# A change to a kernel

A Trainium2 kernel in raw Bass. Each change is traced through the code before it is run; then its result is given, and at the end why.

## The inputs

From the reference program:

~~~python
kernel_name = 'mk_vit_tower_d1_tok_img768_r4_e5d518'
~~~

The reference program's inputs, by name, type and shape:

~~~text
x: float32 [16, 2, 128, 128]
L0_tok_proj_w: float32 [192, 512]
L0_tok_proj_b: float32 [192]
L0_tok_pos_emb: float32 [1, 64, 192]
L0_attn_in_proj_w: float32 [768, 192]
L0_attn_conv_w: float32 [384, 1, 4]
L0_attn_conv_b: float32 [384]
L0_attn_x_proj_w: float32 [80, 384]
L0_attn_dt_proj_w: float32 [384, 48]
L0_attn_dt_proj_b: float32 [384]
L0_attn_A_log: float32 [384, 16]
L0_attn_D: float32 [384]
L0_attn_out_proj_w: float32 [192, 384]
L0_attn_alpha: float32 [384]
L0_attn_feature_gating: float32 [384]
L0_ffn_gate_w: float32 [8, 192]
L0_ffn_w1: float32 [8, 512, 192]
L0_ffn_w2: float32 [8, 192, 512]
L0_ffn_w3: float32 [8, 512, 192]
L0_ffn_ws1: float32 [512, 192]
L0_ffn_ws2: float32 [192, 512]
L0_ffn_ws3: float32 [512, 192]
~~~

## The kernel

This version passes the check below. Parts that the changes do not touch are left out, as marked.

~~~python
import numpy as np
import concourse.bass as bass
import concourse.mybir as mybir
from concourse.alu_op_type import AluOpType as ALU
from contextlib import ExitStack
F32 = mybir.dt.float32
F32R = mybir.dt.float32r
I32 = mybir.dt.int32
U32 = mybir.dt.uint32
ACT = mybir.ActivationFunctionType
AX = mybir.AxisListType
B, C_IN, IMG, PATCH = 16, 2, 128, 16
S = (IMG // PATCH) ** 2
D = 192
DA, DB = 128, D - 128
# ... lines 16 to 18 left out
TT = T // 128
G = 2
# ... lines 21 to 23 left out
I = 384
# ... lines 25 to 43 left out
SLOT_TILES = (2 * T + E * 127) // 128
TILES = TT + SLOT_TILES
# ... lines 46 to 50 left out
def program(nc, xT_d, projT_d, projb_d, pos_d, inT_d, par_d, xpT_d, dtT_d, outT_d, gateT_d, w13T_d, w2T_d, out_d):
    ctx = ExitStack()
    with ctx:
# ... lines 54 to 143 left out
        ones = sb("ones", [128, 128])
        before = sb("before", [128, 128])
# ... lines 146 to 193 left out
        ps = ctx.enter_context(nc.psum_tensor("ps", [128, 8, 512], F32))
# ... lines 195 to 203 left out
        low_ok = sem("low_ok")
# ... lines 205 to 208 left out
        consts_ok = sem("consts_ok")
# ... lines 210 to 215 left out
        tail_x = [sem(f"tail_x{p}") for p in range(2)]
        xn_tr = sem("xn_tr")
# ... lines 218 to 261 left out
        op_mm = sem("op_mm")
        h1_ok = sem("h1_ok")
        zero_ok = sem("zero_ok")
        zero_st = sem("zero_st")
        ids_ok = sem("ids_ok")
        lg_mm = sem("lg_mm")
        lg_ok = sem("lg_ok")
        top_ok = sem("top_ok")
        lmax_ok = sem("lmax_ok")
        lexp_ok = sem("lexp_ok")
        mcum_ok = sem("mcum_ok")
        rank_mm = sem("rank_mm")
        pos_ok = sem("pos_ok")
        te_ok = sem("te_ok")
        scat_st = sem("scat_st")
        xs_ld = [sem(f"xs_ld{r}") for r in range(2)]
        xs_tr = sem("xs_tr")
        x_high_ok = sem("x_high_ok")
        x_low_ok = sem("x_low_ok")
        up_a = sem("up_a")
        up_c = sem("up_c")
        sa_ok = sem("sa_ok")
        hm_ok = sem("hm_ok")
        hm_tr = sem("hm_tr")
        hT_ok = sem("hT_ok")
        down_mm = sem("down_mm")
        ysb_ok = sem("ysb_ok")
        y_st = sem("y_st")
        info_ld = sem("info_ld")
        slots_ok = sem("slots_ok")
        token_ok = sem("token_ok")
        add_start = sem("add_start")
        spare_st = sem("spare_st")
        sum_st = sem("sum_st")
        def pair_bank(p):
            return ps[:, 2 * p + 1, 0:2 * D].rearrange("p (q d) -> p q d", q=2)
        def with_output_bank(t):
            return ps[:, FBANK if t % 2 else 5, 0:D] if t < TPG else pair_bank((t - TPG) // 2)[:, t % 2, :]
        ORDER = [(0, 0), (0, 1), (0, 2), (1, 0), (1, 1), (1, 2), (0, 3), (0, 4), (0, 5), (1, 3), (1, 4), (1, 5)]
        PROJ_BANK = [4, 5, 6, 7, 4, 5, 6, 5, 7, 4, 7, 4]
        YBANK, FBANK = 6, 7
        def of_unit(n):
            return n // (IC * SLICES), n // SLICES % IC, n % SLICES
        def unit_banks(n):
            return ps[:, 2 * (n % 2):2 * (n % 2) + 2, :]
        def summed_banks(z):
            return ps[:, 4 + z % 2, :]
        def stack_banks(z):
            return (5, 6) if z == 0 else (FBANK, 4 + z % 2)
        def half_stacked(z, half):
            return stacked[:, z % 2, :, 2 * half:2 * half + 2, :].rearrange("p j a c -> p j (a c)")
        def u_bank(z):
            return FBANK if z else 1
        def b_bank(g):
            return YBANK if g else 4
        def step_bank(g, i):
            return YBANK if g and i == 1 or i == 2 and not g else FBANK if g else 1 + i
        def yT(z):
            return xnT[:, z % 2, GT * (z // IC):GT * (z // IC + 1)]
        rows_v = rows_d.rearrange("(s p) d -> s p d", p=128)
# ... lines 322 to 335 stand in the diff
            if half == 0:
                act.activation(w13[:, e, 0, :], w13_raw[e][:, 0, :], ACT.Copy).then_inc(high_ok, 1)
                return
            slot = (ENDS.index(v) + 1) % STAGED
            if ENDS.index(v) >= STAGED:
                act.wait_ge(low_ok, ENDS[ENDS.index(v) - STAGED] + 1)
            act.activation(ends_high[DB:, slot, :], w13_raw[e][DB:, 1, :], ACT.Copy)
            act.activation(w13[0:DB, e, 2, :], w13_raw[e][0:DB, 1, :], ACT.Copy).then_inc(high_ok, 1)
        def low_part(eng, v):
            e, half = HALVES[v]
            eng.wait_ge(high_ok, v + 1)
            wait(eng, low_ok, v)
            rows, high = (slice(DB, 128), ends_high[DB:, (ENDS.index(v) + 1) % STAGED, :].bitcast(F32)) if half else (
                slice(0, 128), w13[:, e, 0, :].bitcast(F32))
            eng.tensor_tensor(w13[rows, e, 1 + half, :], w13_raw[e][rows, half, :], high,
                              ALU.subtract).then_inc(low_ok, 1)
        def wait(eng, signal, count):
            if not isinstance(count, int) or count > 0:
                eng.wait_ge(signal, count)
        def pair_x_bank(p):
            return FBANK if p else 4
        def pair_x(p):
            return (xnT[:, :, GT + 256 * p:GT + 256 * (p + 1)],
                    ps[:, pair_x_bank(p), :].rearrange("p (k n) -> p k n", k=2))
        def early_x(s):
            return xnT[:, :, 128 * s:128 * (s + 1)]
        def first_x(k):
            return ps[:, FBANK if k else 4, 0:256].rearrange("p (r n) -> p r n", r=2)
        block = ctx.enter_context(nc.Block())
        FIRST_STEP, CONVERTED = 1, 8
        LOOP_START = TT + 5
        assert (TILES - 2 - LOOP_START) % 2 == 0
        def stage_loop(eng, parts, last, behind):
            def step(s, r, ends):
                for lag, part in parts:
                    if not ends or 0 <= s + lag < TILES:
                        part(s + lag, (r + lag) % 2)
            for s in range(FIRST_STEP, LOOP_START):
                step(s, s % 2, True)
                behind(s)
            with eng.Fori(0, (TILES - 2 - LOOP_START) // 2) as j:
                for s in range(LOOP_START, LOOP_START + 2):
                    step(j * 2 + s, s % 2, False)
            for s in range(TILES - 2, last + 1):
                step(s, s % 2, True)
        @block.sync
        def _(sp):
            xT_v = xT_d.rearrange("(k p) t -> p k t", p=128)
            for t in range(TT):
                sp.dma_start(xT[:, :, 128 * t:128 * (t + 1)], xT_v[:, :, 128 * t:128 * (t + 1)]).then_inc(ld_x[t], 16)
            def load_half(v):
                e, half = HALVES[v]
                if half == 0:
                    sp.dma_start(w13_raw[e][:, 0, :], w13T_d[e, 0:DA, :]).then_inc(raw_ld[v], 16)
                else:
                    for rows in (slice(0, DB), slice(DB, 128)):
                        sp.dma_start(w13_raw[e][rows, 1, :], w13T_d[e, DA:D, :]).then_inc(raw_ld[v], 16)
            def store_c(g):
                sp.wait_ge(ssm_ok, g + 1)
                for h in range(2):
# ... lines 396 to 407 left out
            for z in range(0, SLOT_TILES, 4):
                end = min(z + 4, SLOT_TILES)
                sp.dma_start(rows_v[z:end].rearrange("s p d -> p s d"), zeros[:, 0:end - z, :]).then_inc(zero_st, 16)
# ... lines 411 to 427 left out
            for v in range(IN_SCAN):
# ... lines 429 to 468 left out
            def store_shared(first, end):
                sp.wait_ge(ysb_ok, end)
                sp.dma_start(sum_v[first:end].rearrange("s p d -> p s d"), h0[:, first:end, :]).then_inc(y_st, 16)
# ... lines 472 to 502 left out
        def inputs_of(eng, g, i):
            eng.wait_ge(dt_ok, IC * g + i + 1)
            end = dt[g][:, i, S - 1::S]
            eng.tensor_tensor(end, end, par[:, i, P_ALPHA:P_ALPHA + 1].to_broadcast([128, GB]), ALU.mult).then_inc(end_ok, 1)
# ... lines 507 to 509 left out
        def _(pool):
# ... lines 511 to 520 left out
            pool.affine_select(out=before[:, :], in_=before[:, :], compare_op=ALU.is_gt, fill=0.0, base=0,
                               pattern=[[1, 128]], channel_multiplier=-1).then_inc(consts_ok, 1)
            pool.memset(ones[:, :], 1.0).then_inc(consts_ok, 1)
            pool.iota(iota_i[:, :], pattern=[[1, SLOT_TILES]], base=0, channel_multiplier=0).then_inc(consts_ok, 1)
# ... lines 525 to 568 left out
            for v in range(IN_SCAN, BY_POOL - 1):
                low_part(pool, v)
            pool.wait_ge(low_ok, BY_POOL - 1)
            inverse_deviation(pool, chain, G + 1)
            pool.wait_ge(xn_ok, TPG * (G + 2))
            low_part(pool, BY_POOL - 1)
            pool.wait_ge(low_ok, BY_POOL)
# ... lines 576 to 596 left out
        def transposed_to_sbuf(act, n):
            g = n % G
            act.wait_ge(xn_tr, n + 1)
            banks, end = ((2, 3), DB) if n < G else ((4, FBANK), 128)
            act.activation(xnT[:, 0, g * GT:(g + 1) * GT], ps[:, banks[0], :], ACT.Copy).then_inc(xnT_ok, 1)
            act.activation(xnT[0:end, 1, g * GT:(g + 1) * GT], ps[0:end, banks[1], :], ACT.Copy).then_inc(xnT_ok, 1)
# ... lines 603 to 605 left out
        def _(act):
# ... lines 607 to 626 left out
            def projected(n):
                g, m = ORDER[n]
                act.wait_ge(in_mm, n + 1)
                if m < IC:
                    act.activation(hp[:, g, m, :, K - 1:],
                                   ps[:, PROJ_BANK[n], :].rearrange("p (b s) -> p b s", b=GB),
                                   ACT.Copy).then_inc(hidden_ok, 1)
                else:
                    act.activation(sg[:, g, m - IC, :], ps[:, PROJ_BANK[n], :],
                                   ACT.Copy if g else ACT.Silu).then_inc(hidden_ok, 1)
            def gate_ends(g):
                act.wait_ge(hidden_ok, 4 * IC + 1 if g else 3 * IC)
                for i in range(IC):
                    end = sg[:, g, i, S - 1::S]
                    last = act.activation(end, end, ACT.Copy, scale=par[:, i, P_FG:P_FG + 1])
# ... lines 642 to 656 left out
            def u_high_part(z):
                act.wait_ge(uT_mm, z + 1)
                act.activation(u_high[:, z % IC, :], ps[:, u_bank(z), :], ACT.Copy).then_inc(u_high_ok, 1)
            def u_low_copy(z):
                act.wait_ge(u_less_mm, z - IC)
                act.wait_ge(stack_mm, 2 * z)
                act.activation(u_low[:, :], ps[:, u_bank(z), :], ACT.Copy).then_inc(u_low_ok, 1)
            def u_stacked(z, half):
# ... lines 665 to 669 left out
                for k in range(2):
                    last = act.activation(half_stacked(z, half)[:, 2 * k:2 * k + 2, :],
                                          ps[:, stack_banks(z)[k], :].rearrange("p (j m) -> p j m", j=2), ACT.Copy)
# ... lines 673 to 691 left out
            def y_transposed(z):
# ... lines 693 to 695 left out
                act.activation(yT(z), summed_banks(z), ACT.Copy).then_inc(yT_ok, 1)
# ... lines 697 to 734 left out
            decays_of(4, lambda: u_stacked(2, 1))
            act.wait_ge(zero_st, 16 * -(-SLOT_TILES // 4))
            act.wait_ge(spare_st, 16)
            act.wait_ge(stack_mm, 2 * IC)
            dt_linear(1, 0)
            dt_softplus(1, slice(0, 1))
            for i in range(1, IC):
                dt_linear(1, i)
            dt_softplus(1, slice(1, IC))
            decays_of(5)
            y_transposed(1)
            u_high_part(3)
            decays_of(6, lambda: u_stacked(3, 0))
            u_stacked(3, 1)
            u_high_part(4)
            decays_of(7, lambda: u_low_copy(4))
            y_transposed(2)
            u_stacked(4, 0)
            decays_of(8, lambda: u_stacked(4, 1))
            projected(3 * IC)
            projected(3 * IC + 1)
            def gate_and_high():
                projected(3 * IC + 2)
                u_high_part(5)
            decays_of(9, gate_and_high)
            u_low_copy(5)
            y_transposed(3)
            u_stacked(5, 0)
            decays_of(10, lambda: u_stacked(5, 1))
            decays_of(11, lambda: y_transposed(4))
            act.wait_ge(hidden_ok, 4 * IC)
            act.activation(sg[:, 1, :, :], sg[:, 1, :, :], ACT.Silu).then_inc(hidden_ok, 1)
            gate_ends(1)
            for v in range(4):
                high_part(act, v)
            def x_high(s, r):
                wait(act, up_c, s - 1)
                if isinstance(s, int) and s < TT:
                    source = early_x(s)
                else:
                    act.wait_ge(xs_tr, s + (1 - TT))
                    source = ps[:, 4, 0:256].rearrange("p (k n) -> p k n", k=2)
                act.activation(xs_high[:, r, :, :], source, ACT.Copy).then_inc(x_high_ok, 1)
            def silu(s, r):
                act.wait_ge(up_a, s + 1)
                wait(act, hm_ok, s - 1)
                act.activation(sa[:, r, :], ps[:, r, :], ACT.Silu).then_inc(sa_ok, 1)
            def h_copy(s, r):
                act.wait_ge(hm_tr, s + 1)
                act.activation(hT[:, r, :, :], ps[:, 5, :].rearrange("p (c n) -> p c n", c=HC),
                               ACT.Copy).then_inc(hT_ok, 1)
            def behind(s):
                for v in converted_at(s):
                    high_part(act, v)
            y_transposed(G * IC - 1)
            act.wait_ge(xn_tr, G + 1)
            for k in range(2):
                act.activation(xs_high[:, :, k, :], first_x(k), ACT.Copy).then_inc(x_high_ok, 1)
            transposed_to_sbuf(act, G)
            for v in range(4, 6):
# ... lines 795 to 803 stand in the diff
            act.wait_ge(lmax_ok, 1)
            act.activation(sc[:, :, :], lg[:, :, :], ACT.Exp).then_inc(lexp_ok, 1)
            h_copy(0, 0)
            silu(1, 1)
            act.wait_ge(tail_x[1], 1)
            stage_loop(act, [(1, silu), (0, h_copy), (2, x_high)], TILES - 1, behind)
        @block.vector
        def _(dve):
            link = [0]
            def chain(ins):
                link[0] += 1
                ins.then_inc(dve_c, 1)
                dve.wait_ge(dve_c, link[0])
            def statistics(t, added):
                dve.wait_ge(added, t + 1)
                dve.bn_stats(stats[:, t, :], h0[:, t, :])
            def moments(g, added):
                tiles = range(TPG * g, TPG * (g + 1))
                dve.wait_ge(added, TPG * (g + 1))
                chain(dve.bn_stats(stats[:, tiles[-1], :], h0[:, tiles[-1], :]))
                for t in tiles:
                    last = dve.bn_aggr(mv[:, t, :], stats[:, t, :])
                last.then_inc(aggr_ok, 1)
            def summed_rows(g, add, added, last_norm=None):
                tiles = range(TPG * g, TPG * (g + 1))
                for t in tiles:
                    add(t)
                    if t > tiles[0]:
                        statistics(t - 1, added)
                    if last_norm and t == tiles[last_norm[1]]:
                        normed(last_norm[0])
                moments(g, added)
            def normed(n):
                dve.wait_ge(rstd_ok, n + 1)
                for t in range(TPG * (n % G), TPG * (n % G) + TPG):
                    dve.tensor_scalar(xn[:, t, 0:D], h0[:, t, :], mv[:, t, 0:1], rstd[:, t:t + 1],
                                      ALU.subtract, ALU.mult).then_inc(xn_ok, 1)
                    if n >= G and t % 2:
                        dve.wait_ge(xn_ok, TPG * n + t % TPG + 1)
                        dve.tensor_copy(xn[:, t - 1:t + 1, D:2 * DA], xn[:, t - 1:t + 1, DA:D]).then_inc(ends_ok, 1)
            dve.memset(hp[:, :, :, :, 0:K - 1].rearrange("p g i b s -> p (g i b) s"), 0.0).then_inc(pads_ok, 1)
            dve.wait_ge(ld_pos, 48)
            chain(dve.tensor_tensor(posb[:, :], posb[:, :], projb[:, :], ALU.add))
            dve.memset(decays[:, :, :, :, :, 0].rearrange("p r a b n -> p (r a b n)"), 0.0).then_inc(starts_ok, 1)
            def embedded(t):
                dve.wait_ge(patch_mm, t + 1)
                dve.tensor_tensor(h0[:, t, :], ps[:, t % 2, 0:D], posb[:, :], ALU.add).then_inc(h0_ok, 1)
            summed_rows(0, embedded, h0_ok)
            dve.wait_ge(consts_ok, 3)
            chain(dve.tensor_copy(iota[:, :], iota_i[:, :]))
            normed(0)
            summed_rows(1, embedded, h0_ok)
            normed(1)
            dve.tensor_scalar(steps[:, :], iota[:, 0:TT], 128.0, None, ALU.mult)
            dve.memset(msum[:, :, 0:1], 0.0)
            dve.tensor_scalar(same_expert[:, :, :], iota[:, 0:TT + 1].unsqueeze(1).to_broadcast([128, E, TT + 1]),
                              0.0, None, ALU.is_gt)
            dve.wait_ge(ld_par, 48)
            def scan_coefficients(g):
                dve.wait_ge(xp_mm, g + 1)
# ... lines 864 to 910 left out
            dve.wait_ge(xn_tr, G)
# ... lines 912 to 1063 left out
            def tile_counts():
# ... lines 1065 to 1072 left out
                chain(dve.tensor_tensor_scan(tend[:, :], ones[:, 0:E], ntile[:, :], 0.0, ALU.mult, ALU.add))
# ... lines 1074 to 1081 left out
                chain(dve.tensor_reduce(posf[:, :, :], hot[:, :, :, :], AX.X, ALU.add))
                dve.tensor_copy(pos_i[:, :, :], posf[:, :, :]).then_inc(pos_ok, 1)
            def tile_experts():
                chain(dve.tensor_tensor(tcmp[:, :, :], iota[:, :].unsqueeze(2).to_broadcast([128, SLOT_TILES, E]),
                                        tend[:, :].unsqueeze(1).to_broadcast([128, SLOT_TILES, E]), ALU.is_ge))
                chain(dve.tensor_reduce(tef[:, :], tcmp[:, :, :], AX.X, ALU.add))
                chain(dve.tensor_scalar(tef[:, :], tef[:, :], float(E - 1), None, ALU.min))
                dve.tensor_copy(te[:, :], tef[:, :]).then_inc(te_ok, 1)
            def slot_weights():
                dve.wait_ge(info_ld, 16)
                dve.tensor_copy(token[:, :], info[:, :, TOKEN - 2 * DA])
                for k, same in enumerate((ALU.is_equal, ALU.not_equal)):
                    last = dve.tensor_tensor(chosen[:, k, :], info[:, :, FIRST_EXPERT - 2 * DA], tef[:, :], same)
                chain(last)
                for k in range(2):
                    last = dve.tensor_tensor(chosen[:, k, :], chosen[:, k, :], info[:, :, WEIGHT + k - 2 * DA],
                                             ALU.mult)
                chain(last)
                dve.tensor_tensor(weight[:, :], chosen[:, 0, :], chosen[:, 1, :], ALU.add).then_inc(slots_ok, 1)
                dve.wait_ge(slots_ok, 1)
            def x_low(s, r):
                dve.wait_ge(x_high_ok, s + 1)
                if isinstance(s, int) and s < TT:
                    source = early_x(s)
                else:
                    source = ps[:, 4, 0:256].rearrange("p (k n) -> p k n", k=2)
                dve.tensor_tensor(xs_low[:, r, :, :], source, xs_high[:, r, :, :].bitcast(F32),
                                  ALU.subtract).then_inc(x_low_ok, 1)
            def gated(s, r):
                dve.wait_ge(up_c, s + 1)
                dve.wait_ge(sa_ok, s + 1)
                dve.tensor_tensor(hm[:, r, :], ps[:, 2 + r, :], sa[:, r, :], ALU.mult).then_inc(hm_ok, 1)
            def result(s, r):
                dve.wait_ge(down_mm, s + 1)
                if isinstance(s, int) and s < TT:
                    dve.tensor_tensor(h0[:, s, :], ps[:, 6 + r, 0:D], h0[:, s, :], ALU.add).then_inc(ysb_ok, 1)
                    return
                if not isinstance(s, int) or s >= TT + 2:
                    dve.wait_ge(sum_st, s * 16 + -16 * (TT + 1))
                n = slice(s - TT, s - TT + 1) if isinstance(s, int) else bass.ds(s + -TT, 1)
                dve.tensor_tensor(ysb[:, r, :], ps[:, 6 + r, 0:D], weight[:, n].to_broadcast([128, D]),
                                  ALU.mult).then_inc(ysb_ok, 1)
            def behind(s):
                if s == 1:
                    tile_experts()
                if s == TT - 1:
                    slot_weights()
                for v in low_at(s):
                    low_part(dve, v)
            gated_sum(G * IC - 2)
            normed(G)
            for v in range(IN_SCAN):
                low_part(dve, v)
            gated_sum(G * IC - 1)
            dve.wait_ge(cs_ok, UNITS - 1)
            dve.wait_ge(xnT_ok, 2 * (G + 1))
            dve.wait_ge(x_high_ok, 2)
            for k in range(2):
                dve.tensor_tensor(xs_low[:, :, k, :], first_x(k), xs_high[:, :, k, :].bitcast(F32),
                                  ALU.subtract).then_inc(x_low_ok, 1)
# ... lines 1142 to 1155 stand in the diff
            shifted_logits()
            one_hots()
            token_weights()
# ... lines 1159 to 1164 stand in the diff
        @block.tensor
        def _(pe):
            def transposes(n):
                g = n % G
                banks, end = ((2, 3), DB) if n < G else ((4, FBANK), 128)
                if n == 1:
                    pe.wait_ge(xnT_ok, 2)
                if n == G:
                    pe.wait_ge(yT_ok, G * IC - 1)
                    pe.wait_ge(h1_ok, TPG)
                for q in range(TPG):
                    pe.wait_ge(xn_ok, TPG * n + q + 1)
                    pe.transpose(ps[:, banks[0], 128 * q:128 * (q + 1)], xn[:, TPG * g + q, 0:DA], ident[:, :])
                if n >= G:
                    pe.wait_ge(ends_ok, 2)
                for q in range(TPG):
                    last = pe.transpose(ps[0:end, banks[1], 128 * q:128 * (q + 1)],
                                        xn[:, TPG * g + q, DA:DA + end], ident[:, :])
                last.then_inc(xn_tr, 1)
            def last_transposes(p):
                out = ps[:, pair_x_bank(p), :].rearrange("p (k q n) -> p k q n", k=2, q=2)
                for q in range(2):
                    t = TPG + 2 * p + q
                    pe.wait_ge(xn_ok, G * TPG + t + 1)
                    pe.transpose(out[:, 0, q, :], xn[:, t, 0:DA], ident[:, :])
                pe.wait_ge(ends_ok, p + 3)
                for q in range(2):
# ... lines 1192 to 1197 stand in the diff
                if t >= 2:
                    pe.wait_ge(h0_ok, t - 1)
                for k in range(PK):
                    last = pe.matmul(ps[:, t % 2, 0:D], xT[:, k, 128 * t:128 * (t + 1)], projT[:, k, :],
                                     start=(k == 0), stop=(k == PK - 1))
                last.then_inc(patch_mm, 1)
                if t == TPG + 1:
                    pe.wait_ge(ident_ok, 2)
                    transposes(0)
            PROJ_FREE = {4: 1, 5: 2, 7: 3}
            def project_first(n):
                g, m = ORDER[n]
                if n in PROJ_FREE:
                    pe.wait_ge(hidden_ok, PROJ_FREE[n])
                if n == 2 * IC:
                    pe.wait_ge(dt_lin, IC)
                if n == 2 * IC + 1:
                    pe.wait_ge(stacked_ok, 4)
                if n == 3 * IC:
                    pe.wait_ge(stacked_ok, 10)
                if n == 3 * IC + 2:
                    pe.wait_ge(hidden_ok, 3 * IC + 1)
                pe.matmul(ps[:, PROJ_BANK[n], :], inTa[:, 128 * m:128 * (m + 1)], xnT[:, 0, GT * g:GT * (g + 1)],
                          start=True, stop=False)
            def project_second(n):
                g, m = ORDER[n]
                pe.matmul(ps[:, PROJ_BANK[n], :], inTb[:, 128 * m:128 * (m + 1)], xnT[0:DB, 1, GT * g:GT * (g + 1)],
                          start=False, stop=True).then_inc(in_mm, 1)
            def project(n):
                project_first(n)
                project_second(n)
            def coefficients(g, i):
                if g and i == 0:
                    pe.wait_ge(hidden_ok, 2 * IC + 1)
                pe.wait_ge(h_ok, IC * g + i + 1)
                last = pe.matmul(ps[0:XP, YBANK if g else 0, :], xpT[:, i, :], hid[g][:, i, :],
                                 start=(i == 0), stop=(i == IC - 1))
                if i == IC - 1:
                    last.then_inc(xp_mm, 1)
            def b_transposes(g):
                pe.wait_ge(ssm_ok, g + 1)
                rows = slice(ROW_B, ROW_B + N)
                for q in range(TPG):
                    last = pe.transpose(ps[:, YBANK if g else 0, N * q:N * (q + 1)], ssm[rows, g, 128 * q:128 * (q + 1)],
                                        ident[rows, rows])
                last.then_inc(bt_mm, 1)
            def b_copies(g):
                pe.wait_ge(b_parts_ok, g + 1)
                pe.wait_ge(copies_ok, 10)
                if g:
                    pe.wait_ge(dt_lin, IC + 2)
                else:
                    pe.wait_ge(hidden_ok, 2 * IC)
                width = TPG * N
                for j in range(BLOCKS):
                    for part in range(2):
                        last = pe.matmul(ps[:, b_bank(g), width * j:width * (j + 1)],
                                         spread_b[:, j, BLOCK * (1 - part):BLOCK * (1 - part) + 128],
                                         b_parts[:, part, :], start=(part == 0), stop=(part == 1), skip_group_check=True)
# ... lines 1257 to 1263 left out
                        pe.wait_ge(dt_lin, IC + 1)
                elif i == 2:
                    pe.wait_ge(stacked_ok, 2)
                else:
                    pe.wait_ge(ssm_ok, 1)
                pe.matmul(ps[:, step_bank(g, i), :], dtT[:, 128 * i:128 * (i + 1)], ssm[0:R, g, :],
                          start=True, stop=True).then_inc(dt_mm, 1)
            def u_transposes(z):
                pe.wait_ge(u_ok, z + 1)
                if z == IC:
                    pe.wait_ge(dt_lin, IC * G)
                elif z == G * IC - 1:
                    pe.wait_ge(hidden_ok, 3 * IC + 2)
                elif z == 2:
                    pe.wait_ge(hidden_ok, 3 * IC)
                elif z:
                    pe.wait_ge(stacked_ok, 2 * z)
                for q in range(TPG):
                    last = pe.matmul(ps[:, u_bank(z), 128 * q:128 * (q + 1)], u[:, z % IC, 128 * q:128 * (q + 1)],
                                     ident[:, :], start=(q == 0), stop=True, is_transpose=True,
                                     skip_group_check=True)
                last.then_inc(uT_mm, 1)
            def u_less_high(z):
                pe.wait_ge(u_high_ok, z + 1)
                pe.wait_ge(diag_ok, 1)
                pe.matmul(ps[:, u_bank(z), :], minus[:, :], u_high[:, z % IC, :], start=False, stop=True,
                          skip_group_check=True).then_inc(u_less_mm, 1)
            def u_copies(z, half):
                if half:
                    pe.wait_ge(stacked_ok, 2 * z + 1)
                else:
                    pe.wait_ge(u_high_ok, z + 1)
                    pe.wait_ge(u_low_ok, z + 1)
                    if z == 0:
                        pe.wait_ge(hidden_ok, 2 * IC)
                    elif z == 1:
                        pe.wait_ge(stacked_ok, 2)
                    else:
                        pe.wait_ge(yT_ok, z - 1)
                tokens = slice(256 * half, 256 * (half + 1))
                for j in range(BLOCKS):
                    o = ps[:, stack_banks(z)[j // 2], 256 * (j % 2):256 * (j % 2 + 1)]
                    pe.matmul(o, spread_u[:, j, 2 * BLOCK:], u_high[:, z % IC, tokens], start=True, stop=False,
                              skip_group_check=True)
                    last = pe.matmul(o, spread_u[:, j, 0:128], u_low[:, tokens], start=False, stop=True,
                                     skip_group_check=True)
                last.then_inc(stack_mm, 1)
            pe.wait_ge(xnT_ok, 2)
            pe.wait_ge(ld_par, 48)
            for n in range(IC):
                project(n)
            transposes(1)
            pe.wait_ge(xnT_ok, 2 * G)
            for n in range(IC, 2 * IC):
                project(n)
            pe.wait_ge(ld_mid, 80)
            pe.wait_ge(h0_ok, TT)
            for i in range(IC):
                coefficients(0, i)
            time_step_product(0, 0)
# ... lines 1324 to 1331 stand in the diff
                    pe.wait_ge(scan_ok, n - 1)
                if s in (0, 2):
                    pe.wait_ge(stacked_ok, 2 * (IC * g + i) + 1 + s // 2)
                if i == 0:
                    if g:
                        pe.wait_ge(diag_dve, len(BUILT_BY_DVE) + s + 1)
                    elif s in BUILT_BY_POOL:
                        pe.wait_ge(diag_pool, BUILT_BY_POOL.index(s) + 1)
                    else:
                        pe.wait_ge(diag_dve, BUILT_BY_DVE.index(s) + 1)
                for j in range(BLOCKS):
                    for q in range(2):
                        rows = slice(64 * q, 64 * (q + 1))
                        last = pe.matmul(
                            unit_banks(n)[:, q, :].rearrange("p (n j t) -> p j n t", n=NH, j=BLOCKS)[:, j, :, :],
                            stacked[rows, (IC * g + i) % 2, j, s % TPG, :],
                            diagB[rows, s, j, :, :].rearrange("p n t -> p (n t)"),
                            start=True, stop=True, skip_group_check=True)
                last.then_inc(dbu_mm, 1)
            def summed(n):
                z, s = n // SLICES, n % SLICES
                pe.wait_ge(cs_ok, n + 1)
                if s == 0:
                    if z >= 2:
                        pe.wait_ge(yT_ok, z - 1)
                    elif z == 0:
                        pe.wait_ge(diag_dve, len(BUILT_BY_DVE))
                    if z == G * IC - 2:
                        pe.wait_ge(hidden_ok, 4 * IC)
                    if z == G * IC - 1:
                        pe.wait_ge(h1_ok, TPG - 1)
                t = s % TPG
                for c in range(NH):
                    last = pe.matmul(summed_banks(z)[:, 128 * t:128 * (t + 1)],
                                     states[:, n % SLOTS, 128 * c:128 * (c + 1)], ident[:, :],
                                     start=(s == 0 and c == 0), stop=True, is_transpose=True,
                                     skip_group_check=True)
                last.then_inc(nsum_mm, 1)
            def sum_bank_free(z):
                if z:
                    pe.wait_ge(y_ok, z)
                else:
                    pe.wait_ge(b_parts_ok, G)
                if z == 1:
                    pe.wait_ge(diag_dve, len(BUILT_BY_DVE) + SLICES)
            def time_order(z):
                pe.wait_ge(yT_ok, z + 1)
                for q in range(TPG):
                    last = pe.matmul(ps[:, YBANK, 128 * q:128 * (q + 1)], yT(z)[:, 128 * q:128 * (q + 1)], ident[:, :],
                                     start=(q == 0), stop=True, is_transpose=True, skip_group_check=True)
                last.then_inc(ysum_mm, 1)
            def output(t):
                if t == 0:
                    pe.wait_ge(y_ok, IC)
                    pe.wait_ge(stacked_ok, 2 * G * IC)
                    pe.wait_ge(yT_ok, IC + 1)
                if t >= 2:
                    pe.wait_ge(h1_ok, t - 1)
                for i in range(IC):
                    last = pe.matmul(with_output_bank(t), sg[:, 0, i, 128 * t:128 * (t + 1)], outT[:, i, :],
                                     start=(i == 0), stop=(i == IC - 1))
                last.then_inc(op_mm, 1)
            def pair_output(p, chunks):
                pe.wait_ge(y_ok, IC + chunks[-1] + 1)
                pe.wait_ge(scan_ok, UNITS - 1 + p)
                for q in range(2):
                    t = 2 * p + q
                    for i in chunks:
                        last = pe.matmul(with_output_bank(TPG + t), sg[:, 1, i, 128 * t:128 * (t + 1)], outT[:, i, :],
                                         start=(q == 0 and i == 0), stop=True, skip_group_check=True)
# ... lines 1402 to 1423 left out
                    project_second(2 * IC + (5, 7, 8).index(n))
                if n in (9, 10, 11):
                    coefficients(1, n - 9)
                if n == 12:
                    b_transposes(1)
                if n in (14, 27, 31, 40, 47):
                    sum_bank_free((14, 27, 31, 40, 47).index(n))
                    time_order((14, 27, 31, 40, 47).index(n))
                if n in (15, 16, 17):
                    time_step_product(1, n - 15)
                if n == 18:
                    b_copies(1)
                if n in (30, 32, 33):
                    project_first(3 * IC + (30, 32, 33).index(n))
                if n in (31, 33, 34):
                    project_second(3 * IC + (31, 33, 34).index(n))
                if n in (39, 40, 41, 42):
                    output(n - 39)
            def logits(g):
                if g == 0:
                    pe.wait_ge(xnT_ok, 2 * (G + 1))
                    pe.wait_ge(x_low_ok, 2)
                    pe.wait_ge(yT_ok, G * IC)
                for t in range(TPG * g, TPG * (g + 1)):
                    if g and t % 2 == 0:
                        pe.wait_ge(tail_x[(t - TPG) // 2], 1)
                    o = ps[:, 5 - g, (t - TPG * g) * E:(t - TPG * g + 1) * E]
                    pe.matmul(o, xnT[:, 0, 128 * t:128 * (t + 1)], gateTa[:, :], start=True, stop=False)
                    last = pe.matmul(o, xnT[0:DB, 1, 128 * t:128 * (t + 1)], gateTb[:, :], start=False, stop=True)
                last.then_inc(lg_mm, 1)
            def x_transposes(s, r):
                if isinstance(s, int) and s < TT:
                    return
                pe.wait_ge(xs_ld[r], s * 8 + (16 - 8 * r - 8 * TT))
                pe.wait_ge(x_low_ok, s)
                pe.transpose(ps[:, 4, 0:128], xs[:, r, 0:DA], ident[:, :])
                pe.transpose(ps[:, 4, 128:256], xs[:, r, DA:], ident[:, :]).then_inc(xs_tr, 1)
            def expert(weights, s):
                if isinstance(s, int) and s < TT:
                    return weights[:, 0]
                n = slice(s - TT, s - TT + 1) if isinstance(s, int) else bass.ds(s + -TT, 1)
                return weights[:, 1:E + 1][:, pe.value_load(te[0:1, n], min_val=0, max_val=E - 1)]
            def up_half(s, r, we, c):
                high, low = xs_high[:, r, :, :], xs_low[:, r, :, :]
                o = ps[:, 2 * c + r, :]
                wh, wl, ends = (we[:, k, c * HID:(c + 1) * HID] for k in range(3))
                pe.matmul(o, high[:, 0, :], wh, start=True, stop=False)
                pe.matmul(o, high[:, 0, :], wl, start=False, stop=False)
                pe.matmul(o, low[:, 0, :], wh, start=False, stop=False)
                pe.matmul(o, low[:, 0, :], wl, start=False, stop=False)
                pe.matmul(o, high[:, 1, :], ends, start=False, stop=False)
                return pe.matmul(o, low[:, 1, :], ends, start=False, stop=True)
            def up_first(s, r, we):
                pe.wait_ge(x_low_ok, s + 1)
                wait(pe, hm_ok, s - 1)
                up_half(s, r, we, 0).then_inc(up_a, 1)
            def up_second(s, r, we):
                up_half(s, r, we, 1).then_inc(up_c, 1)
            def up_around(s, r):
# ... lines 1483 to 1491 stand in the diff
                for c in range(HC):
                    last = pe.transpose(ps[:, 5, 128 * c:128 * (c + 1)], hm[:, r, 128 * c:128 * (c + 1)], ident[:, :])
                last.then_inc(hm_tr, 1)
            def down(s, r):
                we = expert(w2, s)
                pe.wait_ge(hT_ok, s + 1)
                wait(pe, ysb_ok, s - 1)
                for c in range(HC):
                    last = pe.matmul(ps[:, 6 + r, 0:D], hT[:, r, c, :], we[:, c * D:(c + 1) * D],
                                     start=(c == 0), stop=(c == HC - 1))
                last.then_inc(down_mm, 1)
            def ranks():
                pe.wait_ge(mcum_ok, 1)
                pe.wait_ge(consts_ok, 3)
                o = ps[:, 4, 0:E * (TT + 1)]
                pe.matmul(o, ones[:, :], mcum[:, :, :].rearrange("p e t -> p (e t)"), start=True, stop=True)
                pe.matmul(o.rearrange("p (e t) -> p e t", e=E)[:, :, 0:TT], before[:, :], msum[:, :, 1:],
                          start=False, stop=True, skip_group_check=True).then_inc(rank_mm, 1)
            def behind(s):
                if s == TT - 2:
                    pe.wait_ge(te_ok, 1)
                    pe.wait_ge(ld_w2, 16 * E)
                    pe.wait_ge(low_ok, len(HALVES))
            shared = w13[:, 0]
            summed(UNITS - 3)
            summed(UNITS - 2)
            pair_output(0, range(IC - 1))
            summed(UNITS - 1)
            transposes(G)
            sum_bank_free(G * IC - 1)
            time_order(G * IC - 1)
            pair_output(1, range(IC - 1))
            for p in range(2):
                pair_output(p, range(IC - 1, IC))
            pe.wait_ge(ld_w2s, 16)
            pe.wait_ge(low_ok, IN_SCAN)
            pe.wait_ge(x_low_ok, 2)
            up_first(0, 0, shared)
            up_second(0, 0, shared)
            logits(0)
            for p in range(2):
                last_transposes(p)
            logits(1)
            pe.wait_ge(h1_ok, TPG + 2)
            up_first(1, 1, shared)
            pe.wait_ge(lg_ok, 1)
            h_transposes(0, 0)
            ranks()
            up_second(1, 1, shared)
            down(0, 0)
            stage_loop(pe, [(1, up_around), (0, down)], TILES - 2, behind)
            h_transposes(TILES - 1, (TILES - 1) % 2)
            down(TILES - 1, (TILES - 1) % 2)
_ARRAYS = ("xT", "projT", "projb", "pos", "inT", "params", "xpT", "dtT", "outT", "gateT", "w13T", "w2T")
def kernel(x, L0_tok_proj_w, L0_tok_proj_b, L0_tok_pos_emb, L0_attn_in_proj_w, L0_attn_conv_w, L0_attn_conv_b,
           L0_attn_x_proj_w, L0_attn_dt_proj_w, L0_attn_dt_proj_b, L0_attn_A_log, L0_attn_D, L0_attn_out_proj_w,
           L0_attn_alpha, L0_attn_feature_gating, L0_ffn_gate_w, L0_ffn_w1, L0_ffn_w2, L0_ffn_w3,
           L0_ffn_ws1, L0_ffn_ws2, L0_ffn_ws3):
    import concourse.bacc as bacc
# ... lines 1551 to 1582 left out
~~~

## The check

Each version is built for the chip and then run in the instruction-level simulator with its race detector on. The run must end, and the outputs must be finite and agree with the reference within bounds. A version can fail by a data race, a semaphore race, a deadlock, NaN or inf, wrong values, a read of memory that it has not written, or a refusal by the build. The simulator fills memory that was never written with NaN and refuses most reads of bytes that still belong to an earlier tile.

## Change 1, to the kernel above

~~~diff
--- before.py
+++ after.py
@@ -322,14 +322,15 @@
         sum_v = out_d.rearrange("(s p) d -> s p d", p=128)
         HALVES = [(0, 0), (0, 1), (1, 0), (1, 1), (2, 0), (2, 1), (5, 0), (5, 1), (3, 1), (3, 0), (4, 0), (4, 1),
                   (6, 0), (6, 1), (7, 0), (7, 1), (8, 0), (8, 1)]
-        IN_SCAN, BY_POOL = 2, 5
+        IN_SCAN, BY_POOL, LAST_CONVERTED = 2, 5, 5
         ENDS = [v for v in range(len(HALVES)) if HALVES[v][1]]
         def converted_at(s):
             first = CONVERTED + 2 * (s - FIRST_STEP)
             return range(first, min(first + 2, len(HALVES)))
         def low_at(s):
             first = BY_POOL + 2 + 2 * (s - FIRST_STEP)
-            return range(first, min(first + 2, len(HALVES)))
+            end = len(HALVES) if s >= LAST_CONVERTED else first + 2
+            return range(first, end)
         def high_part(act, v):
             e, half = HALVES[v]
             act.wait_ge(raw_ld[v], 16 * (1 + half))
@@ -795,9 +796,10 @@
                 high_part(act, v)
             silu(0, 0)
             x_high(2, 0)
-            act.wait_ge(xn_tr, G + 2)
-            out, x = pair_x(0)
-            act.activation(out, x, ACT.Copy).then_inc(tail_x[0], 1)
+            for p in range(2):
+                act.wait_ge(xn_tr, G + 2 + p)
+                out, x = pair_x(p)
+                act.activation(out, x, ACT.Copy).then_inc(tail_x[p], 1)
             for v in range(6, 8):
                 high_part(act, v)
             act.preload_act_table_set("natural_log_exp_and_others")
@@ -1142,14 +1144,10 @@
             second_rows()
             normed(G + 1)
             gated(0, 0)
-            x_low(2, 0)
-            dve.wait_ge(xn_tr, G + 3)
-            out, x = pair_x(1)
-            dve.tensor_copy(out, x).then_inc(tail_x[1], 1)
             read_logits(0)
             largest(0)
             largest_at(0)
-            low_part(dve, BY_POOL)
+            x_low(2, 0)
             read_logits(1)
             largest(1)
             largest_at(1)
@@ -1159,6 +1157,7 @@
             tile_counts()
             slots()
             gated(1, 1)
+            low_part(dve, BY_POOL)
             low_part(dve, BY_POOL + 1)
             result(0, 0)
             stage_loop(dve, [(2, x_low), (1, gated), (0, result)], TILES - 1, behind)
@@ -1192,6 +1191,12 @@
                     t = TPG + 2 * p + q
                     last = pe.transpose(out[:, 1, q, :], xn[:, t, DA:2 * DA], ident[:, :])
                 last.then_inc(xn_tr, 1)
+            def kept_busy(bank, count):
+                for _ in range(count):
+                    pe.matmul(ps[:, bank, 0:128], ones[:, :], ones[:, :], start=True, stop=True,
+                              skip_group_check=True)
+            pe.wait_ge(consts_ok, 3)
+            kept_busy(FBANK, 8)
             pe.wait_ge(ld_proj, 16)
             for t in range(TT):
                 pe.wait_ge(ld_x[t], 16)
@@ -1324,8 +1329,11 @@
             b_transposes(0)
             time_step_product(0, 1)
             b_copies(0)
+            kept_busy(3, 8)
             u_transposes(0)
+            kept_busy(3, 4)
             u_copies(0, 0)
+            kept_busy(3, 4)
             def inputs(n):
                 g, i, s = of_unit(n)
                 if n >= 2:
@@ -1483,9 +1491,12 @@
                 we = expert(w13, s)
                 up_first(s, r, we)
                 h_transposes(s - 1, 1 - r)
-                if not isinstance(s, int) or s + 1 < TILES:
+                first_routed = isinstance(s, int) and s + 1 == TT
+                if not first_routed and (not isinstance(s, int) or s + 1 < TILES):
                     x_transposes(s + 1, 1 - r)
                 up_second(s, r, we)
+                if first_routed:
+                    x_transposes(s + 1, 1 - r)
             def h_transposes(s, r):
                 pe.wait_ge(hm_ok, s + 1)
                 wait(pe, hT_ok, s)
~~~

### Trace

1. Hunks in order.
 - `LAST_CONVERTED = 5` and `low_at`: the trips at which the vector engine runs `low_part`; touches `w13`, `ends_high`, `low_ok`.
 - The scalar engine copies both `pair_x(p)`: banks 4 and 7, `xnT` columns 512 to 1023, `xn_tr`, `tail_x[0..1]`.
 - The vector queue loses its `pair_x(1)` copy; `x_low(2, 0)` moves behind `largest_at(0)`.
 - `low_part(dve, BY_POOL)` moves behind `gated(1, 1)`.
 - `kept_busy`: eight matmuls on `ones` into bank 7 at the start.
 - `kept_busy(3, 8)`, `(3, 4)`, `(3, 4)` around `u_transposes(0)` and `u_copies(0, 0)`: bank 3.
 - `up_around`: for s + 1 == TT the transposes into bank 4 come after `up_second`.

2. Constants: S = 64, T = 1024 and TT = 8. G = 2 gives TPG = 4. `HALVES` has 18 entries; the routed experts are 1 to 8 and `shared` is index 0.

3. `low_at` by hand, with first = 7 + 2(s - 1).
 - Trip 1 gives 7, 8; trip 2 gives 9, 10; trip 4 gives 13, 14.
 - Trip 5 gives range(15, 18): 15, 16, 17.
 - Trip 6 has first = 17, so range(17, 18) yields 17 a second time.
 - Trip 7 has first = 19: empty.
 So `low_part(dve, 17)` runs twice, and `low_ok` ends at 19 instead of 18.

4. Can trip 5 run its third entry? `converted_at(5)` is range(16, 18), so the scalar engine's trip 5 produces `high_ok` 18. Its `silu(6)`, `h_copy(5)` and `x_high(7)` need nothing from the vector engine's trip 6. Staging in `high_part(17)` waits for `ENDS[8 - STAGED] + 1`; `STAGED` is left out, but even the nearest predecessor is 15, which the vector engine issues earlier in trip 5. No cycle there.

5. What does the second `low_part(17)` harm? It rereads `w13_raw[8]` and its `ends_high` slot. No later `high_part` overwrites that slot, since 17 is the last of `ENDS`. It writes the same values into `w13[64:128, 8, 2, :]`. The result is a separate destination, so repetition is idempotent. Its waits, `high_ok` 18 and `low_ok` 17, are already met.

6. Do waits on `low_ok` become ambiguous? The tensor engine waits for `len(HALVES)` = 18 in `behind(6)`. The 18th increment is the first run of 17; the 19th comes later from the same vector queue. Nothing printed waits for 19 or for equality.

7. Does the repeated write race with a tensor read? It stands at the end of vector trip 6, after `x_low(8)`, `gated(7)` and `result(6)`. Tile 8's `up_first` waits only for `x_low_ok` 9 and `hm_ok` 7, both earlier. It may therefore overlap the repeat. It reads `weights[:, 1:E + 1]` at `te[0]`, which counts the experts whose end is at or below tile 0. Expert 0 owning any token makes it 0, hence `w13` index 1; with 2048 assignments over 8 experts that is the expected case. The repeat touches index 8. Tile 9 waits for `x_low_ok` 10, signalled by the vector engine's trip 7 after the repeat, and the Trainium skill's PSUM page gives that queue as strict FIFO. Its vector page also says that a following vector operation, unless it is not held, starts only after the pipe drains. So only tile 8 could overlap, and its real address differs. A checker that took the whole range of the register index would object; this is a residual risk.

8. The scalar `pair_x` loop. `xn_tr` counts transposes(0), (1), (2), last(0), last(1): 1 to 5. The waits are `G + 2 + p` = 4 and 5, which match. `last_transposes(1)` needs `xn_ok` 16 and `ends_ok` 4, both from `normed(G + 1)`. That stands before `gated(0, 0)` and the logits on the vector queue, so it needs none of the scalar work behind the new wait. The pool's low parts 2 to 4 need `high_ok` up to 5, and entries through 5 are issued before this loop. No deadlock.

9. Who orders `xnT` and the banks now? `logits(1)` still has `pe.wait_ge(tail_x[(t - TPG) // 2], 1)` for both values, so the bank 4 overwrite follows the scalar read. Bank 7 is next written by `down(1)`, issued after the same waits. Vector readers of tokens 6 and 7 pass `dve.wait_ge(x_high_ok, s + 1)`, and the scalar queue keeps `act.wait_ge(tail_x[1], 1)` before its loop. The removed wait on `xn_tr` guarded only the removed copy. `read_logits` bodies are left out; `logits(0)` writes bank 5, which no `pair_x` copy reads, `logits(1)` writes bank 4 behind the wait on `tail_x[0]`, and both signal `lg_mm`.

10. `x_low(2, 0)` later: it reads `early_x(2)`, which is SBUF, and `xs_high` slot 0. `x_high(2, 0)` waited for `up_c` 1, so the earlier contents of slot 0 of `xs_low` are consumed. The first waiter for `x_low_ok` 3 is `up_around(2)` in tensor trip 1. Before that trip, `ranks()` waits on `mcum_ok` and `down(0, 0)` on `hT_ok`, neither needing `x_low_ok` 3. No circle.

11. `low_part(dve, 5)` after `gated(1, 1)`: does the scalar engine need `low_ok` 6 before `silu(1, 1)`? `high_part(7)` has index 3 in `ENDS` and waits for `ENDS[3 - STAGED] + 1`. With two stages that is 4, met by the pool and earlier vector work; with one stage it would be 6 and circular. `STAGED` is not printed, though the rotation `(ENDS.index(v) + 1) % STAGED` has a meaning only for at least two. `high_part(8)` stands in scalar trip 1, and with two stages needs 6, which vector work ahead of its loop gives.

12. First `kept_busy`. `ones` is written by `pool.memset(ones[:, :], 1.0).then_inc(consts_ok, 1)`, and the wait is for 3, the count that `ranks()` uses before reading `ones`. Both operands are 128 by 128 fp32 in SBUF, and the output is 512 bytes of one bank. Bank 7's next write is projection 3, by the same engine with `start=True`. The dead values have no reader.

13. Bank 3. Earlier users are `transposes(0)` and `(1)`; the scalar reads are finished at `pe.wait_ge(xnT_ok, 2 * G)`. `step_bank(0, i)` is 1, 2, 6; `b_bank(0)` is 4, `u_bank(0)` is 1, and `stack_banks(0)` is (5, 6). `unit_banks(1)` writes bank 3 later, from the same queue with `start=True`. The Trainium skill's PSUM page clears bits only in the addressed bank, so what `u_transposes(0)` writes in bank 1 is unharmed. Matmuls complete in program order.

14. `up_around(7)`: `up_first(7)`, `h_transposes(6)`, `up_second(7)`, then `x_transposes(8, 0)`, which waits for 16 on `xs_ld[0]` and 8 on `x_low_ok`. `x_high(8)` waits for `xs_tr` 1 and follows `silu(7)` and `h_copy(6)` in its trip. `up_second(7)` has no wait, and `h_transposes(6)` needs `gated(6)` from vector trip 5. In the register loop s is no int, so `first_routed` is false and the transposes are issued once.

15. Weighing. The only slip found is the duplicated conversion 17. It stores identical bytes and its extra increment meets no ambiguous wait; at the real address of tile 8 it should not collide. The riskiest access is that write against `up_first(8)`, separated by `te[0]` and, from tile 9 on, by `pe.wait_ge(x_low_ok, s + 1)`. The forecast is a pass, with a data race as the main alternative.

Verdict before the run: it passes the check (chance of passing: 72 in 100).

### Result

The version failed with a data race.

~~~text
RaceCondition: Single-core race (core 0)
READ(w13_raw8_85) without proper synchronization with prior op WRITE(w13_76) which is DVE instruction #285, but this READ is only synchronized with DVE instructions through #284.
Prior Instruction I-1750 : DVE TensorTensor wait:S[low_ok]>=17 out=[dt.float32r@w13_76_set+1796096:[[27648, 64], [1, 1024]]] in=[dt.float32@w13_raw8_85_set+132096:[[2048, 64], [1, 1024]], dt.float32@ends_high_56_set+196608:[[3072, 64], [1, 1024]]] op=AluOpType.subtract  update:S[low_ok]++1
Current Instruction I-1760 : DVE TensorTensor wait:S[low_ok]>=17 out=[dt.float32r@w13_76_set+1796096:[[27648, 64], [1, 1024]]] in=[dt.float32@w13_raw8_85_set+132096:[[2048, 64], [1, 1024]], dt.float32@ends_high_56_set+196608:[[3072, 64], [1, 1024]]] op=AluOpType.subtract  update:S[low_ok]++1
~~~

## Trying a fix

Step 3 found the repeat; step 5 wrongly cleared it. The message sets a READ of `w13_raw8_85` by I-1760 against I-1750's WRITE to `w13_76`, DVE #285. Both are `low_part(dve, 17)`: trip 5 of `low_at` gives range(15, 18), trip 6 range(17, 18). Each waits for `low_ok` 17, but I-1750's completion makes 18, so the second may read too early. A read clashing with that write suggests that `w13_raw[8]` shares bytes with `w13`; likely rows 1 and 2 of each expert, matching index `1 + half`. A repeat then subtracts from the low part, so a longer wait would still give wrong weights. `s >= LAST_CONVERTED` set it off. The repair must run each half once: trip 5 takes the rest, later trips none. No other printed range repeats a half.

~~~diff
--- before.py
+++ after.py
@@ -330,5 +330,5 @@
         def low_at(s):
             first = BY_POOL + 2 + 2 * (s - FIRST_STEP)
-            end = len(HALVES) if s >= LAST_CONVERTED else first + 2
+            end = first if s > LAST_CONVERTED else len(HALVES) if s == LAST_CONVERTED else first + 2
             return range(first, end)
         def high_part(act, v):
~~~

Trips 1 to 4 give 7 to 14, trip 5 gives 15 to 17, and every later trip an empty range. Conversion 17 runs once and `low_ok` ends at 18, the count the tensor queue awaits before tile 8. The optional write beside tile 8's indexed read disappears too. No wait is added, so no new cycle arises. A fault later in the loop, hidden by the early stop, remains the main risk; a pass is likely. Chance of passing: 88 in 100.

The patched version passed the check.

The pass confirms that running conversion 17 once removes the race and that the check finds no second fault behind it; the patched version was not run on a chip. The patch cures the fault: trip 5 keeps its three conversions, no order is added and nothing of the change is given up. The message sets a read of `w13_raw[8]` against a write of `w13`, so the two share bytes; which rows they share is inferred, since the allocations are left out.

## Why change 1 failed

A vector read of bytes that an earlier vector instruction wrote needs a wait that covers that write or an explicit drain: the check enforces this, and the Trainium skill's vector page says that the automatic drain after each operation does not make such a read safe. Before the change, `min(first + 2, len(HALVES))` gave trip 5 only 15 and 16, trip 6 the single 17, and later trips nothing; the change moved 17 into trip 5 without taking it out of trip 6. A chip would likely be harmed too (not run): even well ordered, a second in-place subtraction would spoil expert 8's weights.

The trace in hindsight. Step 3 found the repeat, `range(17, 18)` on trip 6, and the last step named a data race as the main alternative. Step 5 then dismissed it: "The result is a separate destination, so repetition is idempotent." No printed line shows that `w13_raw[8]` and `w13` are disjoint; the allocations are left out, and the message points to an overlap. Step 5 should have left this open. Step 15 repeated the error with "It stores identical bytes", and so took the tensor read of tile 8, not the repeat's own read, for the riskiest access.

Step 5 also treated "already met" waits as harmless. The printed `wait(eng, low_ok, v)` asks for 17, which the end of conversion 16 supplies, so it could never order the repeat behind the first run of 17. That gap was visible.

Step 7 tested the repeat only against tensor reads, never against the first run. The queue order and the drain that it cites would not have settled that case, since neither makes a write visible to a later vector read.

Steps 4 and 11 left `STAGED` open; the message's `ends_high` row of 3072 elements against 1024 per slot implies three, and their conclusions stand.

To carry over. When a change to a loop's range makes an index come round twice, test the repeat against its own first run: whether its wait covers that run's completion, and whether its input may share bytes with its output, before calling it idempotent.
